# A change to a kernel

A Trainium2 kernel in raw Bass. Each change is traced through the code before it is run; then its result is given, and at the end why.

## The inputs

From the reference program:

~~~python
kernel_name = 'mk_flamingo_gated_d1_seqx_r4_d8b72b'
~~~

The reference program's inputs, by name, type and shape:

~~~text
x: float32 [8, 512, 256]
ctx_1024: float32 [8, 1024, 256]
g_xattn: float32 [1]
g_ffn: float32 [1]
L0_xattn_cos: float32 [1024, 32]
L0_xattn_sin: float32 [1024, 32]
L0_xattn_ln_lat_g: float32 [256]
L0_xattn_ln_lat_b: float32 [256]
L0_xattn_ln_ctx_g: float32 [256]
L0_xattn_ln_ctx_b: float32 [256]
L0_xattn_Wq: float32 [256, 1024]
L0_xattn_Wkv: float32 [256, 2048]
L0_xattn_Wo: float32 [1024, 256]
L0_xattn_bo: float32 [256]
L0_ffn_router_w: float32 [64, 256]
L0_ffn_correction_bias: float32 [64]
L0_ffn_up_w: float32 [64, 256, 128]
L0_ffn_down_w: float32 [64, 128, 256]
L0_ffn_shared_up_w: float32 [256, 512]
L0_ffn_shared_down_w: float32 [512, 256]
~~~

## The kernel

This version passes the check below. Parts that the changes do not touch are left out, as marked.

~~~python
from contextlib import ExitStack
import concourse.bass as bass
from concourse import mybir
ALU = mybir.AluOpType
ACT = mybir.ActivationFunctionType
F32 = mybir.dt.float32
FR = mybir.dt.float32r
P = 128
B, N, S, D = 8, 512, 1024, 256
H, DH = 16, 64
PAIRS = H // 2
NT = N // P
# ... lines 13 to 15 left out
CH = 2 * N
EXP_LO = 1.670170079024566e-05
EXP_HI = 59874.14171519782
SCALE = DH ** -0.5
def f32(ap):
    return ap.bitcast(F32)
class Persistent:
    def __init__(self, nc, ctx):
        def sb(name, shape, dt=F32):
            return ctx.enter_context(nc.sbuf_tensor(name, shape, dt))
        self.ident = sb("ident", [P, P])
        self.x1 = sb("x1", [P, B * NT, D])
        self.cos = sb("cos", [P, ST, DH // 2])
        self.sin = sb("sin", [P, ST, DH // 2])
        self.gain = sb("gain", [P, 2, C2])
        self.shift = sb("shift", [P, 2, C2])
        self.gates = sb("gates", [P, 2])
        self.minus_half = sb("minus_half", [P, NT])
        self.ones = sb("ones", [P, 1])
        self.eps = sb("eps", [P, 1])
def setup(nc, pers, ins, w_dram, wo_dram):
    with ExitStack() as ctx:
        def sb(name, shape, dt=F32):
            return ctx.enter_context(nc.sbuf_tensor(name, shape, dt))
        def sem(name):
            return ctx.enter_context(nc.semaphore(name))
        raw = sb("w_raw", [P, C2, 3, PAIRS, P])
# ... lines 43 to 46 left out
        wq_loaded, wo_loaded, consts_loaded = sem("wq_loaded"), sem("wo_loaded"), sem("consts_loaded")
        hi_done, lo_done, stored = sem("hi_done"), sem("lo_done"), (sem("stored_even"), sem("stored_odd"))
        wo_hi_done, wo_lo_done, wo_stored = sem("wo_hi_done"), sem("wo_lo_done"), sem("wo_stored")
        zeroed, selected = sem("zeroed"), sem("selected")
        block = ctx.enter_context(nc.Block())
        @block.sync
        def _(sp):
# ... lines 54 to 58 left out
            for half in range(2):
                sp.dma_start(wo_raw[half * DH:(half + 1) * DH], ins["Wo"].rearrange("(h d) n -> d h n", d=DH)
                             ).then_inc(wo_loaded, 16)
            for b in range(B):
                sp.dma_start(pers.x1[:, b * NT:(b + 1) * NT, :],
                             ins["x"][b].rearrange("(t p) c -> p t c", p=P)).then_inc(consts_loaded, 16)
            for g in range(PAIRS + 1):
# ... lines 66 to 70 left out
            for j in range(PAIRS):
                for hh in range(2):
                    head = 2 * ((j + 7 - hh) % PAIRS) + hh
                    sp.dma_start(wo_dram[j, :, hh], f32(wo_split[:, head])).then_inc(wo_stored, 16)
            sp.wait_ge(stored[0], 16 * (PAIRS // 2 + 1))
            sp.wait_ge(stored[1], 16 * (PAIRS // 2))
            sp.wait_ge(wo_stored, 16 * H)
            sp.wait_ge(consts_loaded, 16 * B)
        @block.scalar
        def _(act):
            loads = sem("small_loads")
            act.dma_start(pers.cos[:], ins["cos"].rearrange("(t p) d -> p t d", p=P)).then_inc(loads, 16)
            act.dma_start(pers.sin[:], ins["sin"].rearrange("(t p) d -> p t d", p=P)).then_inc(loads, 16)
            for k, who in enumerate(("lat", "ctx")):
                for c in range(C2):
                    act.dma_start(pers.gain[:, k, c:c + 1], ins[f"ln_{who}_g"][c * P:(c + 1) * P].unsqueeze(1)
                                  ).then_inc(loads, 16)
                    act.dma_start(pers.shift[:, k, c:c + 1], ins[f"ln_{who}_b"][c * P:(c + 1) * P].unsqueeze(1)
# ... lines 89 to 92 left out
            act.activation(pers.gates[:], gates_in[:], ACT.Tanh).then_inc(hi_done, 1)
            act.wait_ge(wo_loaded, 32)
            act.activation(wo_split[:, :, 0], wo_raw[:], ACT.Copy).then_inc(wo_hi_done, 1)
        @block.gpsimd
        def _(pool):
            pool.memset(pers.ident[:], 0.0).then_inc(zeroed, 1)
            pool.memset(pers.minus_half[:], -0.5)
            pool.memset(pers.eps[:], EPS)
            pool.memset(pers.ones[:], 1.0).then_inc(zeroed, 1)
            pool.wait_ge(zeroed, 2)
            pool.affine_select(out=pers.ident[:], in_=pers.ident[:], compare_op=ALU.not_equal, fill=1.0,
                               base=0, pattern=[[-1, P]], channel_multiplier=1).then_inc(selected, 1)
            pool.wait_ge(selected, 1)
        @block.vector
        def _(dve):
            hi = sem("w_hi")
            dve.wait_ge(wq_loaded, 16 * 4)
            for g in range(PAIRS + 1):
                pair = g % PAIRS
                if g >= 2:
                    dve.wait_ge(stored[g % 2], 16 * (g // 2))
                def parts(part, c):
                    queries = raw[:, c, 0, pair].rearrange("p (h d) -> p h d", h=2).unsqueeze(2)
                    return ((split[:, g % 2, part, c, 0:2], raw[:, c, 1:3, pair]),
                            (split[:, g % 2, part, c, 2:4].rearrange("p h (r d) -> p h r d", r=2),
                             queries.broadcast_to([P, 2, 2, DH])))
                for c in range(C2):
                    for dst, src in parts(0, c):
                        dve.tensor_copy(dst, src).then_inc(hi, 1)
                dve.wait_ge(hi, 2 * C2 * (g + 1))
                for c in range(C2):
                    for (dst, src), (high, _) in zip(parts(1, c), parts(0, c)):
                        last = dve.tensor_tensor(dst, src, f32(high), ALU.subtract)
                last.then_inc(lo_done, 1)
            dve.wait_ge(wo_hi_done, 1)
            dve.tensor_tensor(wo_split[:, :, 1], wo_raw[:], f32(wo_split[:, :, 0]), ALU.subtract
                              ).then_inc(wo_lo_done, 1)
def attention(nc, pers, ins, w_dram, wo_dram):
    with ExitStack() as ctx:
        def sb(name, shape, dt=F32):
            return ctx.enter_context(nc.sbuf_tensor(name, shape, dt))
        def sem(name):
            return ctx.enter_context(nc.semaphore(name))
        x_nat = sb("x_nat", [P, NT, D])
        stats = sb("stats", [P, NT, 6])
        moments = sb("moments", [P, NT, 2])
        power = sb("power", [P, 3, NT])
        affine = sb("affine", [P, C2, N])
        ctx_t = sb("ctx_t", [P, 2, C2, S], FR)
        lat_t = sb("lat_t", [P, 2, C2, N], FR)
        w = sb("w", [P, 2, 2, C2, 4, P], FR)
        wo = sb("wo", [P, 2, 2, D], FR)
        k_t = sb("k_t", [P, 2, 2, S], FR)
        v = sb("v", [P, 2, ST, 2, P], FR)
        q_t = sb("q_t", [P, 2, 2, 2, N], FR)
        rope_c = sb("rope_c", [P, 2, 2, DH])
        rope_s = sb("rope_s", [P, 2, 2, DH])
        k_rot = sb("k_rot", [P, 2, 2, DH])
        k_nat = sb("k_nat", [P, 2, 2, P], FR)
        e = sb("e", [P, 4, CH])
        e_hi = sb("e_hi", [P, 4, CH], FR)
        e_lo = sb("e_lo", [P, 4, CH], FR)
        e_sum = sb("e_sum", [P, CH])
        e_fold = sb("e_fold", [P, 2, N])
        o_hi = sb("o_hi", [P, 2, N], FR)
        o_lo = sb("o_lo", [P, 2, N], FR)
        settle = sb("settle_a", [P, 1])
        r_den = sb("r_den", [P, 2, NT])
        scores = ctx.enter_context(nc.psum_tensor("scores", [P, 2, CH], F32))
        ps_o = ctx.enter_context(nc.psum_tensor("ps_o", [P, N], F32))
        ps_kv = ctx.enter_context(nc.psum_tensor("ps_kv", [P, N], F32))
        ps_kt = ctx.enter_context(nc.psum_tensor("ps_kt", [P, N], F32))
        ps_y = ctx.enter_context(nc.psum_tensor("ps_y", [P, 2, D], F32))
        DEN = 256
        init = sem("init")
        x_loaded = sem("x_loaded")
        stats_done, rstd_step, rstd_done = sem("stats_done"), sem("rstd_step"), sem("rstd_done")
        normed, turned = sem("normed"), sem("turned")
        t_aff, t_hi, t_lo = sem("t_aff"), sem("t_hi"), sem("t_lo")
        w_loaded, wo_loaded = (sem("w_loaded_even"), sem("w_loaded_odd")), sem("wo_loaded")
        s_scores, s_exp, s_clip, s_ehi, s_elo, s_sum = (sem("s_scores"), sem("s_exp"), sem("s_clip"),
                                                         sem("s_ehi"), sem("s_elo"), sem("s_sum"))
        s_pv, s_ohi, s_olo = sem("s_pv"), sem("s_ohi"), sem("s_olo")
        s_kv, s_m0, s_vhi, s_vlo = sem("s_kv"), sem("s_m0"), sem("s_vhi"), sem("s_vlo")
# ... lines 177 to 191 stand in the diff
                if before:
                    before(b)
                with eng.Fori(0, PAIRS // 2) as i:
                    for jj in range(2):
                        g = b * PAIRS + i * 2 + jj
                        j = i * 2 + jj
                        if per_iteration:
                            per_iteration(g, j, jj)
                        for c in range(8):
                            step(g, jj, c, True, True)
            g = B * PAIRS
            if per_iteration:
# ... lines 204 to 210 stand in the diff
        def _(sp):
            sp.dma_start(f32(w[:, 0]).rearrange("p a c t m -> p (a c t m)"), w_dram[0]).then_inc(w_loaded[0], 16)
            def before(b):
                for half in range(2):
                    sp.wait_ge(turned, 1 + b * 6 + 2 + 2 * half)
                    sp.dma_start(x_nat[:], ins["ctx"][bass.ds(b, 1), half * N:(half + 1) * N, :].rearrange(
                        "a (t p) c -> p (a t) c", p=P)).then_inc(x_loaded, 16)
            def per_iteration(g, j, jj):
                if not (isinstance(g, int)):
                    sp.wait_ge(s_kv, 1 + g * 8)
                    sp.dma_start(f32(w[:, 1 - jj]).rearrange("p a c t m -> p (a c t m)"),
                                 w_dram[bass.ds(j + 1, 1)].rearrange("a p n -> (a p) n")).then_inc(w_loaded[1 - jj], 16)
                sp.wait_ge(s_m2, 1 + g * 6 + 4)
                sp.dma_start(f32(wo[:]), wo_dram[bass.ds(j, 1)].rearrange("a p h k n -> (a p) h k n")).then_inc(wo_loaded, 16)
            loop(sp, (lambda *a: None, before, per_iteration))
            g = B * PAIRS + 1
            sp.wait_ge(s_m2, 1 + 6 * B * PAIRS + 8)
            sp.dma_start(f32(wo[:]), wo_dram[1]).then_inc(wo_loaded, 16)
            sp.wait_ge(w_loaded[0], 16 * (B * PAIRS // 2 + 1))
            sp.wait_ge(w_loaded[1], 16 * (B * PAIRS // 2))
            sp.wait_ge(wo_loaded, 16 * (B * PAIRS + 2))
# ... lines 232 to 237 stand in the diff
                    pe.wait_ge(normed, b * 3 + u + 1)
                    if u:
                        pe.wait_ge(t_aff, b * 6 + 2 * u)
                    else:
                        pe.wait_ge(s_m2, 1 + b * (6 * PAIRS) + 4)
                        pe.wait_ge(s_kte, 1 + b * (8 * PAIRS))
                    for c in range(C2):
                        bank = (ps_kt[:], ps_y[:].rearrange("p a n -> p (a n)"))[c]
                        for t in range(NT):
                            mm = pe.transpose(bank[:, t * P:(t + 1) * P], x_nat[:, t, c * P:(c + 1) * P],
                                              pers.ident[:])
                        mm.then_inc(turned, 1)
            def step(g, jj, c, project, attend):
                att = 1 - jj
                q4 = c % 4
                if c == 0 and project:
                    pe.wait_ge(t_lo, 1 + g // PAIRS * 6 + 6)
                    pe.wait_ge(w_loaded[jj], (g - jj) // 2 * 16 + 16)
                if attend:
                    pe.wait_ge(s_exp, 1 + g * 8 + c)
                    if c == 0:
# ... lines 259 to 265 stand in the diff
                            mm = pe.matmul(scores[:, c % 2, r * N:(r + 1) * N],
# ... lines 267 to 283 stand in the diff
                            mm = pe.matmul(ps_kv[:, 0:2 * P], ctx_t[:, a, cc, c * P:(c + 1) * P],
                                           w[:, jj, bb, cc, 0:2].rearrange("p t m -> p (t m)"),
# ... lines 286 to 306 stand in the diff
                    pe.wait_ge(s_m2, 1 + use + 4)
                    pe.wait_ge(s_olo, g * 2 + (1 if hh else 2))
                    pe.wait_ge(wo_loaded, g * 16 + 16)
                    for i in range(2):
                        t = 2 * half + i
                        for k, (o_part, wpart) in enumerate(((o_hi, 0), (o_hi, 1), (o_lo, 0))):
                            mm = pe.matmul(ps_y[:, i, :], o_part[:, hh, t * P:(t + 1) * P], wo[:, hh, wpart, :],
# ... lines 314 to 323 stand in the diff
                    x4 = (c + 2) % 4
                    hh = ((c + 6) % 8) // 4
                    buf = att if c >= 2 else 1 - att
                    pe.wait_ge(s_elo, 1 + g * 8 + c)
                    if c in (2, 6):
                        pe.wait_ge(s_olo, g * 2 + (1 if c == 2 else 2))
                    for r in range(2):
                        s = 2 * x4 + r
                        for part, e_part in enumerate((e_hi, e_lo)):
                            mm = pe.matmul(ps_o[:], v[:, buf, s, hh, :], e_part[:, x4, r * N:(r + 1) * N],
                                           start=(x4 == 0 and r == 0 and part == 0),
                                           stop=(x4 == 3 and r == 1 and part == 1))
                    mm.then_inc(s_pv, 1)
                if c == 7:
                    project_out(0, 1, base + 5)
            loop(pe, (step, before, None))
        @block.scalar
        def _(act):
            act.wait_ge(init, 1)
            def before(b):
                for u in range(3):
                    dst = (lat_t[:, 0], ctx_t[:, 0, :, 0:N], ctx_t[:, 0, :, N:S])[u]
                    for c in range(C2):
                        act.wait_ge(t_aff, b * 6 + 2 * u + c + 1)
                        act.activation(dst[:, c], affine[:, c], ACT.Copy).then_inc(t_hi, 1)
            def step(g, jj, c, project, attend):
                if attend or c == 0:
# ... lines 351 to 381 stand in the diff
            for k, t in enumerate((v[:, 0], v[:, 1], k_t[:, 1], q_t[:, 1], k_nat[:, 1], e_hi[:, 2:4], e_lo[:, 2:4])):
                n = len(t.shape) - 1
                names = "abcd"[:n]
                flat = f32(t).rearrange(f"p {' '.join(names)} -> p ({' '.join(names)})") if n > 1 else f32(t)
                pool.memset(flat, 0.0)
            pool.memset(e[:], 1.0)
            pool.memset(e_fold[:], 1.0)
# ... lines 389 to 398 stand in the diff
                def do(out, in0, in1, op):
                    nonlocal k
                    pool.tensor_tensor(out, in0, in1, op).then_inc(rstd_step, 1)
                    k += 1
                    pool.wait_ge(rstd_step, b * 8 + k)
                var = moments[:, :, 1]
                a, r, rr = power[:, 0], power[:, 1], power[:, 2]
                eps = pers.eps[:].broadcast_to([P, NT])
                for u in range(3):
                    pool.wait_ge(stats_done, b * 3 + u + 1)
                    do(a, var, eps, ALU.add)
                    if u:
                        pool.tensor_tensor(rr, a, pers.minus_half[:], ALU.pow).then_inc(rstd_done, 1)
                    else:
                        do(rr, a, pers.minus_half[:], ALU.pow)
                        do(r, rr, rr, ALU.mult)
                        do(r, r, var, ALU.mult)
                        do(r, r, eps, ALU.add)
# ... lines 417 to 437 stand in the diff
        def _(dve):
            dve.wait_ge(init, 1)
            half_cols = DH // 2
            def before(b):
                for u in range(3):
                    if u == 0:
                        src = pers.x1[:, bass.ds(b * NT, NT), :]
                        dve.wait_ge(turned, 1 + b * 6)
                    else:
                        src = x_nat[:]
                        dve.wait_ge(x_loaded, b * 32 + 16 * u)
                    for t in range(NT):
                        dve.bn_stats(stats[:, t], src[:, t]).then_inc(bn_done, 1)
                    dve.wait_ge(bn_done, b * 12 + 4 * u + 4)
                    dve.memset(settle[:], 0.0)
                    for t in range(NT):
                        st = dve.bn_aggr(moments[:, t], stats[:, t])
                    st.then_inc(stats_done, 1)
                    dve.wait_ge(stats_done, b * 3 + u + 1)
                    dve.wait_ge(rstd_done, b * 3 + u + 1)
                    for t in range(NT):
                        st = dve.tensor_scalar(x_nat[:, t], src[:, t], moments[:, t, 0:1], power[:, 2, t:t + 1],
                                               ALU.subtract, ALU.mult)
                    st.then_inc(normed, 1)
                    dst = (lat_t, ctx_t[:, :, :, 0:N], ctx_t[:, :, :, N:S])[u]
                    k = 0 if u == 0 else 1
                    for c in range(C2):
                        bank = (ps_kt[:], ps_y[:].rearrange("p a n -> p (a n)"))[c]
                        dve.wait_ge(turned, 1 + b * 6 + 2 * u + c + 1)
                        dve.wait_ge(t_lo, 1 + b * 6 + 2 * u)
                        dve.tensor_scalar(affine[:, c], bank, pers.gain[:, k, c:c + 1], pers.shift[:, k, c:c + 1],
                                          ALU.mult, ALU.add).then_inc(t_aff, 1)
                    for c in range(C2):
# ... lines 471 to 500 stand in the diff
                        row = x1_row(g, hh, t)
# ... lines 502 to 533 stand in the diff
TG = 2 * N
GT = TG // P
NE = E_R + E_S
ROUTE_SCALE = 2.5
TAKEN = -3.0e38
def ffn(nc, pers, ins, out):
    groups = B * N // TG
    with ExitStack() as ctx:
        def sb(name, shape, dt=F32):
            return ctx.enter_context(nc.sbuf_tensor(name, shape, dt))
        def sem(name):
            return ctx.enter_context(nc.semaphore(name))
        bo = sb("bo", [P, D])
        bias = sb("bias", [P, E_R])
        router = sb("router", [E_R, D])
        router_t = sb("router_t", [P, C2, E_R])
        earlier = sb("earlier", [P, GROUPS_R, GROUPS_R])
        pick = sb("pick", [P, E_R])
# ... lines 552 to 574 left out
        act_r = sb("act_r", [P, 2, N])
        act_g = sb("act_g", [P, 2, N])
        g_hi = sb("g_hi", [P, 2, N], FR)
        g_lo = sb("g_lo", [P, 2, N], FR)
# ... lines 579 to 583 left out
        ps_h = ctx.enter_context(nc.psum_tensor("ps_h", [P, 2, N], F32))
        ps_c = ctx.enter_context(nc.psum_tensor("ps_c", [P, 2, N], F32))
        ps_acc = ctx.enter_context(nc.psum_tensor("ps_acc", [P, C2, 2, N], F32))
        loaded, made, turned_w = sem("f_loaded"), sem("f_made"), sem("turned_w")
        router_done, gbo_done, pick_done = sem("router_done"), sem("gbo_done"), sem("pick_done")
        link, var_done, rstd_step, rstd_done = sem("link"), sem("var_done"), sem("f_rstd_step"), sem("f_rstd_done")
        x_normed, x_turned, x_copied, x_high, x_low = (sem("x_normed"), sem("x_turned"), sem("x_copied"),
                                                       sem("x_high"), sem("x_low"))
        logits_done, tanh_done, gates_done, gates_turned, gates_t_done = (
            sem("logits_done"), sem("tanh_done"), sem("gates_done"), sem("gates_turned"), sem("gates_t_done"))
        up_loaded = [sem("up_loaded_even"), sem("up_loaded_odd")]
        dn_loaded = [sem("dn_loaded_even"), sem("dn_loaded_odd")]
        up_hi, up_lo, dn_hi, dn_lo, sel_done = sem("up_hi"), sem("up_lo"), sem("dn_hi"), sem("dn_lo"), sem("sel_done")
        s_up, s_dn, s_relu, s_u, s_g, s_ghi, s_glo = (sem("s_up"), sem("s_dn"), sem("s_relu"), sem("s_u"),
                                                      sem("s_g"), sem("s_ghi"), sem("s_glo"))
        y_copied, y_turned, y_added, out_stored = sem("y_copied"), sem("y_turned"), sem("y_added"), sem("out_stored")
# ... lines 600 to 613 left out
        def _(sp):
# ... lines 615 to 629 left out
            def visit(g, x, e, static):
                par = x % 2 if isinstance(x, int) else (-1 - static) % 2
                base = g * NE + x
                if not is_last(static, 2):
                    sp.wait_ge(up_lo, base + 1)
                    nxt = (x + 2, None) if static in (0, 1) else (None, (e if e is not None else x - E_S) + 2)
                    load_up(*nxt, par)
                if not is_last(static, 1):
                    if static != 0:
                        sp.wait_ge(dn_lo, 1 + base)
# ... lines 640 to 652 left out
        def _(pool):
            for counted in (out_stored, y_added, dn_lo):
                pool.sem_inc(counted, 1)
            pool.tensor_tensor(f32(pick[:]), pers.ident[:, 0:E_R], pers.ident[:, E_R:P], ALU.add).then_inc(made, 1)
            pool.memset(earlier[:], 1.0).then_inc(made, 1)
            pool.wait_ge(made, 2)
            pool.affine_select(out=earlier[:], in_=earlier[:], compare_op=ALU.is_gt, fill=0.0, base=0,
                               pattern=[[1, GROUPS_R], [-1, GROUPS_R]], channel_multiplier=0).then_inc(made, 1)
            pool.wait_ge(made, 3)
            def choose(e, par):
                pool.tensor_tensor(pool_settle[:], pers.ones[:], pers.ones[:], ALU.mult)
                src = pick[:, e:e + 1] if isinstance(e, int) else pick[:, bass.ds(e, 1)]
                pool.tensor_copy(sel[:, par], src.broadcast_to([P, P])).then_inc(sel_done, 1)
            def visit(g, x, e, static):
                par = x % 2 if isinstance(x, int) else (-1 - static) % 2
                base = g * NE + x
                if not is_last(static, 1):
                    pool.wait_ge(up_hi, base + 2)
                    pool.tensor_tensor(up_w[:, 1 - par, 1], up_raw[:, 1 - par], f32(up_w[:, 1 - par, 0]),
                                       ALU.subtract).then_inc(up_lo, 1)
                    if static not in (0, 1, 2):
                        nxt = (e if e is not None else x - E_S) + 1
                        pool.wait_ge(s_up, base * 2)
                        choose(nxt, 1 - par)
                pool.wait_ge(dn_hi, base + 1)
                pool.tensor_tensor(dn_w[:, par, 1], dn_raw[:, par], f32(dn_w[:, par, 0]), ALU.subtract
                                   ).then_inc(dn_lo, 1)
            with pool.Fori(0, groups) as g:
                pool.wait_ge(var_done, g + 1)
                pool.tensor_tensor(rstd[:, 0], moments[:, :, 1], pers.eps[:].broadcast_to([P, GT]), ALU.add
# ... lines 683 to 686 left out
                pool.tensor_tensor(up_w[:, 0, 1], up_raw[:, 0], f32(up_w[:, 0, 0]), ALU.subtract).then_inc(up_lo, 1)
                experts(pool, visit)(g)
        @block.tensor
        def _(pe):
            pe.wait_ge(loaded, 48)
            for c in range(C2):
                mm = pe.transpose(ps_c[:, 0, c * E_R:(c + 1) * E_R], router[:, c * P:(c + 1) * P],
                                  pers.ident[0:E_R, 0:E_R])
            mm.then_inc(turned_w, 1)
            def down(g, base, par, static, n, last):
                pe.wait_ge(s_glo, base * 2 + n + 1)
                if n == 0:
                    pe.wait_ge(dn_lo, 1 + base + 1)
                first = static == 0
                for m in range(C2):
                    for k, (wp, gp) in enumerate(((0, g_hi), (0, g_lo), (1, g_hi))):
                        mm = pe.matmul(ps_acc[:, m, n], dn_w[:, par, wp, m * P:(m + 1) * P], gp[:, n],
                                       start=(first and k == 0), stop=(last and k == 2))
                mm.then_inc(s_dn, 1)
            def visit(g, x, e, static):
                par = x % 2 if isinstance(x, int) else (-1 - static) % 2
                base = g * NE + x
                for n in range(2):
                    if n == 0:
                        pe.wait_ge(up_lo, base + 1)
                        if e is not None:
                            pe.wait_ge(sel_done, g * E_R + e + 1)
                    if static != 0:
                        pe.wait_ge(s_relu, base * 2 + n - 1)
                    k = 0
                    for c in range(C2):
                        for wp, xp in ((0, 0), (0, 1), (1, 0)):
                            mm = pe.matmul(ps_h[:, n], up_w[:, par, wp, c], x_t[:, xp, c, n * N:(n + 1) * N],
                                           start=(k == 0), stop=(k == 5))
                            k += 1
                    if e is not None:
                        if static != E_S and not (isinstance(e, int) and e == 0):
                            pe.wait_ge(s_u, g * (2 * E_R) + e * 2 + n + 1)
                        mm = pe.matmul(ps_c[:, n], sel[:, par], gate_t[:, n * N:(n + 1) * N], start=True, stop=True)
                    mm.then_inc(s_up, 1)
                    if static != 0:
                        down(g, base - 1, 1 - par, (static - 1 if static >= 0 else 99), n, False)
            with pe.Fori(0, groups) as g:
# ... lines 730 to 734 left out
                for c in range(C2):
                    for n in range(2):
                        for t in range(GT // 2):
                            mm = pe.transpose(ps_acc[:, c, n, t * P:(t + 1) * P],
                                              x_nat[:, n * (GT // 2) + t, c * P:(c + 1) * P], pers.ident[:])
                        mm.then_inc(x_turned, 1)
                pe.wait_ge(x_copied, g * 4 + 4)
                for t in range(GT):
                    for c in range(C2):
                        mm = pe.matmul(ps_c[:, 0, t * E_R:(t + 1) * E_R], x_f[:, c, t * P:(t + 1) * P],
                                       router_t[:, c], start=(c == 0), stop=(c == C2 - 1))
                mm.then_inc(logits_done, 1)
                pe.wait_ge(gates_done, g + 1)
                for n in range(2):
                    for t in range(GT // 2):
                        mm = pe.transpose(ps_h[:, n, t * P:(t + 1) * P],
                                          f32(gate_parts[:, n * (GT // 2) + t]).rearrange("p k e -> p (k e)"),
                                          pers.ident[:])
                    mm.then_inc(gates_turned, 1)
# ... lines 754 to 759 left out
                for t in range(GT):
                    bank = ps_acc[:, t // 4, (t % 4) // 2]
                    for c in range(C2):
                        o = ((t % 2) * C2 + c) * P
                        mm = pe.transpose(bank[:, o:o + P], y_t[:, c, t * P:(t + 1) * P], pers.ident[:])
                    mm.then_inc(y_turned, 1)
        @block.scalar
        def _(act):
# ... lines 768 to 770 left out
            def high(g, base, n, first):
                act.wait_ge(s_g, base * 2 + n + 1)
                if not first:
                    act.wait_ge(s_dn, base * 2 + n - 1)
                act.activation(g_hi[:, n], act_g[:, n], ACT.Copy).then_inc(s_ghi, 1)
            def visit(g, x, e, static):
                par = x % 2 if isinstance(x, int) else (-1 - static) % 2
                base = g * NE + x
                half = (x // 2) if isinstance(x, int) else None
                for n in range(2):
                    act.wait_ge(s_up, base * 2 + n + 1)
                    if static != 0:
                        act.wait_ge(s_g, base * 2 + n - 1)
                    act.activation(act_r[:, n], ps_h[:, n], ACT.Relu).then_inc(s_relu, 1)
                    if n == 0:
                        if static != 0:
                            high(g, base - 1, 1, static == 1)
                        if not is_last(static, 1):
                            act.wait_ge(up_loaded[1 - par], (g * (NE // 2) + (x + 1 - (1 - par)) // 2) * 16 + 16)
                            if static != 0:
                                act.wait_ge(s_up, base * 2)
                            act.activation(up_w[:, 1 - par, 0], up_raw[:, 1 - par], ACT.Copy).then_inc(up_hi, 1)
                        act.wait_ge(dn_loaded[par], (g * (NE // 2) + (x - par) // 2) * 16 + 16)
                        if static not in (0, 1):
                            act.wait_ge(s_dn, base * 2 - 2)
                        act.activation(dn_w[:, par, 0], dn_raw[:, par], ACT.Copy).then_inc(dn_hi, 1)
                    else:
                        high(g, base, 0, static == 0)
            with act.Fori(0, groups) as g:
                for c in range(C2):
                    for n in range(2):
                        act.wait_ge(x_turned, g * 4 + 2 * c + n + 1)
                        act.activation(x_f[:, c, n * N:(n + 1) * N], ps_acc[:, c, n], ACT.Copy).then_inc(x_copied, 1)
# ... lines 804 to 812 left out
                act.activation(up_w[:, 0, 0], up_raw[:, 0], ACT.Copy).then_inc(up_hi, 1)
                for n in range(2):
                    act.wait_ge(gates_turned, g * 2 + n + 1)
                    act.activation(gate_t[:, n * N:(n + 1) * N], ps_h[:, n], ACT.Copy).then_inc(gates_t_done, 1)
# ... lines 817 to 819 left out
                for c in range(C2):
                    for n in range(2):
                        act.activation(y_t[:, c, n * N:(n + 1) * N], ps_acc[:, c, n], ACT.Copy,
                                       scale=pers.gates[:, 1:2]).then_inc(y_copied, 1)
        @block.vector
        def _(dve):
# ... lines 826 to 828 left out
            dve.tensor_scalar(bo[:], bo[:], pers.gates[:, 0:1], None, ALU.mult).then_inc(gbo_done, 1)
            dve.wait_ge(gbo_done, 2)
            def low(base, n):
                dve.wait_ge(s_ghi, base * 2 + n + 1)
                dve.tensor_tensor(g_lo[:, n], act_g[:, n], f32(g_hi[:, n]), ALU.subtract).then_inc(s_glo, 1)
            def visit(g, x, e, static):
                base = g * NE + x
                for n in range(2):
                    dve.wait_ge(s_relu, base * 2 + n + 1)
# ... lines 838 to 944 left out
        pers = Persistent(nc, ctx)
# ... lines 946 to 962 left out
~~~

## The check

Each version is built for the chip and then run in the instruction-level simulator with its race detector on. The run must end, and the outputs must be finite and agree with the reference within bounds. A version can fail by a data race, a semaphore race, a deadlock, NaN or inf, wrong values, a read of memory that it has not written, or a refusal by the build. The simulator fills memory that was never written with NaN and refuses most reads of bytes that still belong to an earlier tile. The race detector takes semaphore waits and drains, with what follows from them, as order. Queue order serves between TensorE's matmuls and transposes, except in the row-tile case below; on another engine it does not order a compute instruction's write after an earlier compute instruction's read, whatever the distance. It also counts as data races, when nothing orders them, two engines on one PSUM bank and 32-partition quadrant, reads included; two matmuls from different row tiles of one tiling mode into one bank and quadrant; and two Pool instructions in which different Q7 cores both read or both write the same 16 partitions, the cores being counted from each operand's start partition. A wait on an engine's compute instruction covers its earlier compute instructions. Most reads of SBUF or PSUM bytes last written under another tensor's name are refused, padding included.

## Change 1, to the kernel above

~~~diff
--- before.py
+++ after.py
@@ -177,15 +177,11 @@
         s_rope, s_rot, s_khi, s_klo, s_kt, s_kte = (sem("s_rope"), sem("s_rot"), sem("s_khi"), sem("s_klo"),
                                                     sem("s_kt"), sem("s_kte"))
         s_q, s_qhi, s_den, s_y, s_m2 = sem("s_q"), sem("s_qhi"), sem("s_den"), sem("s_y"), sem("s_m2")
-        bn_done = sem("bn_done")
-        KV_USE = [0, 1, 3, 4, 5, 6, 8, 9]
-        DEN_USE = {2: 2, 6: 7}
-        Q_USE = {0: 0, 1: 1}
+        bn_done, s_rden, s_gate = sem("bn_done"), sem("s_rden"), sem("s_gate")
+        DEN_HEAD = {2: 1, 6: 0}
+        QUERIES = {0: 0, 2: 1}
+        OUT = {4: (1, 0), 5: (1, 1)}
         SUM_FREE = [1, 1, 2, 3]
-        def den_use(g, c, project, attend):
-            if project:
-                return g * 10 + DEN_USE[c]
-            return B * PAIRS * 10 + ((c == 6) if attend else 2)
         def loop(eng, tail):
             step, before, per_iteration = tail
             with eng.Fori(0, B) as b:
@@ -204,7 +200,7 @@
                 per_iteration(g, 0, 0)
             for c in range(8):
                 step(g, 0, c, False, True)
-            for c in range(5):
+            for c in range(6):
                 step(g + 1, 1, c, False, False)
         block = ctx.enter_context(nc.Block())
         @block.sync
@@ -232,6 +228,7 @@
         @block.tensor
         def _(pe):
             pe.wait_ge(init, 1)
+            pe.matmul(ps_kv[:], v[:, 1, 0, 0, :], q_t[:, 1, 0, 0, :], start=True, stop=True)
             pe.matmul(ps_o[:], v[:, 1, 0, 0, :], q_t[:, 1, 0, 0, :], start=True, stop=False)
             def before(b):
                 for u in range(3):
@@ -259,7 +256,7 @@
                         pe.wait_ge(s_m2, 1 + g * 6)
                         pe.wait_ge(s_kte, 1 + g * 8)
                     if c == 3:
-                        pe.wait_ge(s_kte, 1 + g * 8 + 1)
+                        pe.wait_ge(s_kte, 1 + g * 8 + 2)
                     for r in range(2):
                         s = 2 * q4 + r
                         for part in range(2):
@@ -267,17 +264,8 @@
                                            k_t[:, att, c // 4, s * P:(s + 1) * P],
                                            q_t[:, att, c // 4, part, :], start=(part == 0), stop=(part == 1))
                     mm.then_inc(s_scores, 1)
-                if c in DEN_USE:
-                    hh = 1 if c == 2 else 0
-                    if attend or c == 2:
-                        pe.wait_ge(s_m0, 1 + den_use(g, c, project, attend))
-                        pe.wait_ge(s_sum, g * 8 + (4 if c == 2 else 8))
-                        for t in range(NT):
-                            mm = pe.matmul(ps_kv[:, DEN + t:DEN + t + 1], e_fold[:, hh, t * P:(t + 1) * P],
-                                           pers.ones[:], start=True, stop=True)
-                        mm.then_inc(s_den, 1)
                 if project:
-                    pe.wait_ge(s_m0, 1 + g * 10 + KV_USE[c])
+                    pe.wait_ge(s_m0, 1 + g * 8 + c + 1)
                     k = 0
                     for cc in range(C2):
                         for a, bb in ((0, 0), (0, 1), (1, 0)):
@@ -286,21 +274,32 @@
                                            start=(k == 0), stop=(k == 5))
                             k += 1
                     mm.then_inc(s_kv, 1)
-                if project or (attend and c == 0):
-                    buf = jj if c else 1 - jj
+                turn = project or (attend and c < 2)
+                if turn or c in DEN_HEAD:
+                    if turn:
+                        pe.wait_ge(s_kte, 1 + g * 8 + c)
+                    if turn and (c + 7) % 8 in DEN_HEAD:
+                        pe.wait_ge(s_rden, g * 2 + (1 if c == 3 else 2))
+                if c in DEN_HEAD and (attend or c == 2):
+                    hh = DEN_HEAD[c]
+                    pe.wait_ge(s_sum, g * 8 + (4 if c == 2 else 8))
+                    for t in range(NT):
+                        mm = pe.matmul(ps_kt[:, DEN + t:DEN + t + 1], e_fold[:, hh, t * P:(t + 1) * P],
+                                       pers.ones[:], start=True, stop=True)
+                    mm.then_inc(s_den, 1)
+                if turn:
                     pe.wait_ge(s_klo, 1 + g * 8 + c)
-                    pe.wait_ge(s_kte, 1 + g * 8 + c)
                     for hh in range(2):
-                        mm = pe.transpose(ps_kt[:, hh * P:(hh + 1) * P], f32(k_nat[:, (c + 1) % 2, hh]), pers.ident[:])
+                        mm = pe.transpose(ps_kt[:, hh * P:(hh + 1) * P], f32(k_nat[:, c % 2, hh]), pers.ident[:])
                     mm.then_inc(s_kt, 1)
-                if project and c in Q_USE:
-                    pe.wait_ge(s_m2, 1 + g * 6 + 4 + Q_USE[c])
+                if project and c in QUERIES:
+                    head = QUERIES[c]
+                    pe.wait_ge(s_m2, 1 + g * 6 + 4 + head)
                     k = 0
                     for cc in range(C2):
                         for a, bb in ((0, 0), (0, 1), (1, 0)):
-                            wq = w[:, jj, bb, cc, 2 + c]
-                            mm = pe.matmul(ps_y[:].rearrange("p a n -> p (a n)"), wq, lat_t[:, a, cc, :],
-                                           start=(k == 0), stop=(k == 5))
+                            mm = pe.matmul(ps_y[:].rearrange("p a n -> p (a n)"), w[:, jj, bb, cc, 2 + head],
+                                           lat_t[:, a, cc, :], start=(k == 0), stop=(k == 5))
                             k += 1
                     mm.then_inc(s_q, 1)
                 def project_out(hh, half, use):
@@ -314,10 +313,8 @@
                                            start=(k == 0), stop=(k == 2))
                     mm.then_inc(s_y, 1)
                 base = g * 6 if project else B * PAIRS * 6 - 2 + (0 if attend else 4)
-                if c == 3:
-                    project_out(1, 0, base + 2)
-                if c == 4:
-                    project_out(1, 1, base + 3)
+                if c in OUT:
+                    project_out(*OUT[c], base + 2 + OUT[c][1])
                 if c == 7:
                     project_out(0, 0, base + 4)
                 if attend or c < 2:
@@ -351,31 +348,33 @@
                     act.wait_ge(s_clip, 1 + g * 8 + c)
                     act.wait_ge(s_pv, 1 + g * 8 + c)
                     act.activation(e_hi[:, (c + 3) % 4], e[:, (c + 3) % 4], ACT.Copy).then_inc(s_ehi, 1)
-                if c in (2, 6) and (attend or c == 2):
-                    hh = 1 if c == 2 else 0
+                if c in DEN_HEAD and (attend or c == 2):
+                    hh = DEN_HEAD[c]
                     act.wait_ge(s_pv, 1 + g * 8 + c + 2)
                     act.activation(o_hi[:, hh], ps_o[:], ACT.Copy).then_inc(s_ohi, 1)
+                if project and c - 1 in QUERIES:
+                    head = QUERIES[c - 1]
+                    act.wait_ge(s_q, g * 2 + head + 1)
+                    act.activation(q_t[:, jj, head, 0], ps_y[:].rearrange("p a n -> p (a n)"), ACT.Copy
+                                   ).then_inc(s_qhi, 1)
+                if attend:
+                    act.wait_ge(s_scores, g * 8 + c + 1)
+                    act.wait_ge(s_sum, g * 8 + 4 * (c // 4) + SUM_FREE[c % 4])
+                    act.activation(e[:, c % 4], scores[:, c % 2], ACT.Exp, scale=SCALE).then_inc(s_exp, 1)
                 if project:
                     act.wait_ge(s_kv, 1 + g * 8 + c + 1)
                     act.activation(v[:, jj, c, :, 0:DH], ps_kv[:, P:2 * P].rearrange("p (h d) -> p h d", h=2),
                                    ACT.Copy).then_inc(s_vhi, 1)
-                if project or (attend and c == 0):
-                    buf = jj if c else 1 - jj
-                    s = (c + 7) % 8
+                if project or (attend and c < 2):
+                    buf = jj if c >= 2 else 1 - jj
+                    s = (c + 6) % 8
                     act.wait_ge(s_kt, g * 8 + c + 1)
                     act.activation(k_t[:, buf, :, s * P:(s + 1) * P],
                                    ps_kt[:, 0:2 * P].rearrange("p (h n) -> p h n", h=2), ACT.Copy).then_inc(s_kte, 1)
-                if project and c in Q_USE:
-                    act.wait_ge(s_q, g * 2 + c + 1)
-                    act.activation(q_t[:, jj, c, 0], ps_y[:].rearrange("p a n -> p (a n)"), ACT.Copy).then_inc(s_qhi, 1)
-                if attend:
-                    act.wait_ge(s_scores, g * 8 + c + 1)
-                    act.wait_ge(s_sum, g * 8 + 4 * (c // 4) + SUM_FREE[c % 4])
-                    act.wait_ge(s_elo, 1 + g * 8 + c + 0)
-                    act.activation(e[:, c % 4], scores[:, c % 2], ACT.Exp, scale=SCALE).then_inc(s_exp, 1)
-                if project:
+                if project or (attend and c == 0):
                     act.wait_ge(s_rot, g * 8 + c + 1)
-                    act.activation(k_nat[:, c % 2, :, 0:DH], k_rot[:, c % 2], ACT.Copy).then_inc(s_khi, 1)
+                    act.activation(k_nat[:, (c + 1) % 2, :, 0:DH], k_rot[:, (c + 1) % 2], ACT.Copy
+                                   ).then_inc(s_khi, 1)
             loop(act, (step, before, None))
         @block.gpsimd
         def _(pool):
@@ -389,10 +388,10 @@
             pool.memset(e_sum[:], 0.0).then_inc(init, 1)
             pool.wait_ge(init, 1)
             pool.sem_inc(s_pv, 2 + 1)
-            pool.sem_inc(s_sum, 4)
+            pool.sem_inc(s_sum, 2)
             pool.sem_inc(s_exp, 1 + 1)
             pool.sem_inc(s_m2, 4 + 1)
-            for counted in (s_clip, s_elo, t_lo, turned, s_klo, s_kte, s_m0, s_kv):
+            for counted in (s_clip, s_elo, t_lo, turned, s_klo, s_kte, s_m0, s_kv, s_vhi):
                 pool.sem_inc(counted, 1)
             def before(b):
                 k = 0
@@ -417,21 +416,22 @@
                         do(r, r, pers.minus_half[:], ALU.pow)
                         pool.tensor_tensor(rr, r, rr, ALU.mult).then_inc(rstd_done, 1)
             def step(g, jj, c, project, attend):
-                if project:
+                if project or (attend and c == 0):
+                    buf = (c + 1) % 2
                     pool.wait_ge(s_rope, g * 8 + c + 1)
-                    pool.tensor_tensor(k_rot[:, c % 2, :, 0:DH // 2], rope_c[:, c % 2, :, 0:DH // 2],
-                                       rope_s[:, c % 2, :, DH // 2:DH], ALU.subtract)
-                    pool.tensor_tensor(k_rot[:, c % 2, :, DH // 2:DH], rope_c[:, c % 2, :, DH // 2:DH],
-                                       rope_s[:, c % 2, :, 0:DH // 2], ALU.add).then_inc(s_rot, 1)
-                q = c % 4
-                if attend and q:
-                    head = g * 8 + 4 * (c // 4) + 4
-                    pool.wait_ge(s_clip, 1 + g * 8 + c + 1)
+                    pool.tensor_tensor(k_rot[:, buf, :, 0:DH // 2], rope_c[:, buf, :, 0:DH // 2],
+                                       rope_s[:, buf, :, DH // 2:DH], ALU.subtract)
+                    pool.tensor_tensor(k_rot[:, buf, :, DH // 2:DH], rope_c[:, buf, :, DH // 2:DH],
+                                       rope_s[:, buf, :, 0:DH // 2], ALU.add).then_inc(s_rot, 1)
+                q = (c + 3) % 4
+                if q and (attend or c == 0):
+                    head = g * 8 + (0 if c == 0 else 4 if c < 5 else 8)
+                    pool.wait_ge(s_clip, 1 + g * 8 + c)
                     pool.wait_ge(s_sum, head + q - 1)
                     pool.tensor_tensor(e_sum[:], e[:, 0] if q == 1 else e_sum[:], e[:, q], ALU.add).then_inc(s_sum, 1)
                     if q == 3:
                         pool.wait_ge(s_sum, head + 3)
-                        pool.tensor_tensor(e_fold[:, c // 4], e_sum[:, 0:N], e_sum[:, N:2 * N], ALU.add
+                        pool.tensor_tensor(e_fold[:, 0 if c == 4 else 1], e_sum[:, 0:N], e_sum[:, N:2 * N], ALU.add
                                            ).then_inc(s_sum, 1)
             loop(pool, (step, before, None))
         @block.vector
@@ -471,30 +471,50 @@
                         dve.wait_ge(t_hi, b * 6 + 2 * u + c + 1)
                         dve.tensor_tensor(dst[:, 1, c], affine[:, c], f32(dst[:, 0, c]), ALU.subtract).then_inc(t_lo, 1)
             def step(g, jj, c, project, attend):
+                if project or (attend and c == 0):
+                    buf = (c + 1) % 2
+                    tile = (c + 7) % 8
+                    vbuf = jj if c else 1 - jj
+                    dve.wait_ge(s_vhi, 1 + g * 8 + c)
+                    keys = ps_kv[:, 0:P].rearrange("p (a d) -> p a d", d=half_cols)
+                    for table, dst in ((pers.cos, rope_c), (pers.sin, rope_s)):
+                        last = dve.tensor_tensor(dst[:, buf].rearrange("p h (k d) -> p (h k) d", k=2), keys,
+                                                 table[:, tile].unsqueeze(1).broadcast_to([P, 4, half_cols]), ALU.mult)
+                    last.then_inc(s_rope, 1)
+                    dve.tensor_tensor(v[:, vbuf, tile, :, DH:P], ps_kv[:, P:2 * P].rearrange("p (h d) -> p h d", h=2),
+                                      f32(v[:, vbuf, tile, :, 0:DH]), ALU.subtract).then_inc(s_m0, 1)
+                if c in DEN_HEAD and (attend or c == 2):
+                    hh = DEN_HEAD[c]
+                    dve.wait_ge(s_ohi, g * 2 + (1 if c == 2 else 2))
+                    dve.tensor_tensor(o_lo[:, hh], ps_o[:], f32(o_hi[:, hh]), ALU.subtract).then_inc(s_olo, 1)
+                if project and c - 1 in QUERIES:
+                    head = QUERIES[c - 1]
+                    dve.wait_ge(s_qhi, g * 2 + head + 1)
+                    dve.tensor_tensor(q_t[:, jj, head, 1], ps_y[:].rearrange("p a n -> p (a n)"),
+                                      f32(q_t[:, jj, head, 0]), ALU.subtract).then_inc(s_m2, 1)
                 if attend or c == 0:
                     x4 = (c + 3) % 4
                     dve.wait_ge(s_ehi, g * 8 + c + 1)
                     dve.tensor_tensor(e_lo[:, x4], e[:, x4], f32(e_hi[:, x4]), ALU.subtract).then_inc(s_elo, 1)
-                if c in (2, 6) and (attend or c == 2):
-                    hh = 1 if c == 2 else 0
-                    dve.wait_ge(s_ohi, g * 2 + (1 if c == 2 else 2))
-                    dve.tensor_tensor(o_lo[:, hh], ps_o[:], f32(o_hi[:, hh]), ALU.subtract).then_inc(s_olo, 1)
-                    dve.wait_ge(s_den, g * 2 + (1 if c == 2 else 2))
-                    dve.reciprocal(r_den[:, hh], ps_kv[:, DEN:DEN + NT]).then_inc(s_m0, 1)
-                if project:
-                    dve.wait_ge(s_vhi, g * 8 + c + 1)
-                    keys = ps_kv[:, 0:P].rearrange("p (a d) -> p a d", d=half_cols)
-                    for table, dst in ((pers.cos, rope_c), (pers.sin, rope_s)):
-                        last = dve.tensor_tensor(dst[:, c % 2].rearrange("p h (k d) -> p (h k) d", k=2), keys,
-                                                 table[:, c].unsqueeze(1).broadcast_to([P, 4, half_cols]), ALU.mult)
-                    last.then_inc(s_rope, 1)
-                    dve.tensor_tensor(v[:, jj, c, :, DH:P], ps_kv[:, P:2 * P].rearrange("p (h d) -> p h d", h=2),
-                                      f32(v[:, jj, c, :, 0:DH]), ALU.subtract).then_inc(s_m0, 1)
-                if project and c in Q_USE:
-                    dve.wait_ge(s_qhi, g * 2 + c + 1)
-                    dve.tensor_tensor(q_t[:, jj, c, 1], ps_y[:].rearrange("p a n -> p (a n)"),
-                                      f32(q_t[:, jj, c, 0]), ALU.subtract).then_inc(s_m2, 1)
-                def add_out(hh, half, n_y, slot):
+                if attend:
+                    dve.wait_ge(s_exp, 1 + g * 8 + c + 2)
+                    dve.tensor_scalar(e[:, c % 4], e[:, c % 4], EXP_HI, EXP_LO, ALU.min, ALU.max).then_inc(s_clip, 1)
+                if project or (attend and c == 0):
+                    buf = (c + 1) % 2
+                    dve.wait_ge(s_khi, g * 8 + c + 1)
+                    dve.tensor_tensor(k_nat[:, buf, :, DH:P], k_rot[:, buf], f32(k_nat[:, buf, :, 0:DH]),
+                                      ALU.subtract).then_inc(s_klo, 1)
+                if c in DEN_HEAD and (attend or c == 2):
+                    hh = DEN_HEAD[c]
+                    n = g * 2 + (1 if c == 2 else 2)
+                    dve.wait_ge(s_den, n)
+                    if project:
+                        dve.wait_ge(s_kte, 1 + g * 8 + c + 1)
+                    dve.reciprocal(r_den[:, hh], ps_kt[:, DEN:DEN + NT]).then_inc(s_rden, 1)
+                    dve.wait_ge(s_rden, n)
+                    dve.tensor_scalar(r_gate[:, hh], r_den[:, hh], pers.gates[:, 0:1], None, ALU.mult
+                                      ).then_inc(s_gate, 1)
+                def add_out(hh, half, n_y):
                     dve.wait_ge(s_y, n_y)
                     for i in range(2):
                         t = 2 * half + i
@@ -502,32 +522,20 @@
                         last = dve.scalar_tensor_tensor(out=row, in0=ps_y[:, i, :], scalar=r_gate[:, hh, t:t + 1],
                                                         in1=row, op0=ALU.mult, op1=ALU.add)
                     last.then_inc(s_m2, 1)
-                if c in (3, 7) and (attend or c == 3):
-                    hh = 1 if c == 3 else 0
-                    dve.wait_ge(s_m0, 1 + den_use(g, 2 if c == 3 else 6, project, attend) + 1)
-                    dve.tensor_scalar(r_gate[:, hh], r_den[:, hh], pers.gates[:, 0:1], None, ALU.mult).then_inc(s_gate, 1)
-                    dve.wait_ge(s_gate, g * 2 + (1 if c == 3 else 2))
-                if c == 3:
-                    add_out(1, 0, g * 4 + 1, c)
-                if c == 4:
-                    add_out(1, 1, g * 4 + 2, c)
-                if attend:
-                    dve.wait_ge(s_exp, 1 + g * 8 + c + 2)
-                    dve.tensor_scalar(e[:, c % 4], e[:, c % 4], EXP_HI, EXP_LO, ALU.min, ALU.max).then_inc(s_clip, 1)
-                if project:
-                    dve.wait_ge(s_khi, g * 8 + c + 1)
-                    dve.tensor_tensor(k_nat[:, c % 2, :, DH:P], k_rot[:, c % 2], f32(k_nat[:, c % 2, :, 0:DH]),
-                                      ALU.subtract).then_inc(s_klo, 1)
+                if c in OUT:
+                    if c == 4:
+                        dve.wait_ge(s_gate, g * 2 + 1)
+                    add_out(*OUT[c], g * 4 + 1 + OUT[c][1])
                 if c == 7:
-                    add_out(0, 0, g * 4 + 3, c)
-                    add_out(0, 1, g * 4 + 4, c)
+                    dve.wait_ge(s_gate, g * 2 + 2)
+                    add_out(0, 0, g * 4 + 3)
+                    add_out(0, 1, g * 4 + 4)
             def x1_row(g, hh, t):
                 batch = ((g + (7 if hh == 0 else 6)) // PAIRS + B - 1) % B
                 if isinstance(batch, int):
                     return pers.x1[:, batch * NT + t, :]
                 return pers.x1[:, bass.ds(batch * NT + t, 1), :].rearrange("p a n -> p (a n)")
             r_gate = sb("r_gate", [P, 2, NT])
-            s_gate = sem("s_gate")
             loop(dve, (step, before, None))
 E_R, E_S = 64, 4
 GROUPS_R, PER_G, TOP_G, TOP_K = 8, 8, 4, 8
~~~

### Trace

1. Hunks in order.
- Names: `s_rden` and `s_gate` become semaphores here. `KV_USE`, `DEN_USE`, `Q_USE` and `den_use` go. `DEN_HEAD`, `QUERIES` and `OUT` come.
- `loop`: the tail runs `range(6)` instead of `range(5)`.
- PE start: a zero matmul into `ps_kv`.
- PE scores: the wait at c == 3 on `s_kte` goes from `+1` to `+2`.
- PE projection: the denominator moves from `ps_kv` to `ps_kt` columns 256 to 259. The `s_m0` wait becomes `1 + g * 8 + c + 1` in place of the `KV_USE` form.
- PE turn: it runs for `project or (attend and c < 2)` and reads `k_nat[:, c % 2]` instead of `(c + 1) % 2`. Queries move to c = 0 and 2, and output projections to c = 4 and 5.
- ACT: reordered. `k_t` tile is `(c + 6) % 8`, `k_nat` slot is `(c + 1) % 2`, and the `s_elo` wait before Exp is removed.
- Pool start: `s_sum` starts at 2 instead of 4, and `s_vhi` starts at 1.
- Pool step: `k_rot` slot is `(c + 1) % 2`, and sums lag one step.
- DVE: rope and V low part lag one step. The reciprocal reads `ps_kt`, the gate product follows it at once, and `add_out` loses an argument.

2. PE start. Does DVE's first `ps_kv` read follow the zero matmul? DVE at g = 0, c = 0 waits only `s_vhi >= 1`, which Pool's `sem_inc` meets. Before that, `before(0)` on DVE runs `dve.wait_ge(turned, ...)` up to the value that PE's transposes give, and those come after the zero matmul on PE. A wait on an engine's compute instruction covers its earlier compute instructions, so the read is ordered. The operands `v[:, 1]` and `q_t[:, 1]` are memset before `init`, so they are written.

3. DVE projection use at g = 0, c = 0: `buf = 1`, `tile = 7`, `vbuf = 1`. It reads `ps_kv` (zeros) and `v[:, 1, 7, :, 0:DH]` (memset), and writes `rope_c[:, 1]`, `rope_s[:, 1]` and the low part of `v`. The increment takes `s_m0` from 1 to 2. PE's `s_m0` wait needs care here: the diff line reads `1 + g * 8 + c + 1`, which is 2 at c = 0. DVE supplies 2 from its dummy pass before any projection, so there is no cycle: that pass waits only `s_vhi >= 1`.

4. The K chain at c = 0. Pool waits `s_rope >= 1` and writes `k_rot[:, 1]`. ACT waits `s_rot >= 1` and writes `k_nat[:, 1, :, 0:DH]`. DVE waits `s_khi >= 1` and writes `k_nat[:, 1, :, DH:P]`, which takes `s_klo` from 1 to 2. At c = 1 the same chain writes slot `(1 + 1) % 2 = 0`, which takes `s_klo` to 3.

5. The PE turn at g = 0, c = 0. `turn` is true because `project` is true. The waits are `s_kte >= 1` and `s_klo >= 1`, and both start at 1. The read is `f32(k_nat[:, c % 2, hh])`, which is slot 0. Who has written slot 0 by then? The chain of step 4 writes slot 1 at c = 0 and reaches slot 0 only at c = 1.

6. Could the initialisation close it? The Pool memset list is printed and unchanged: `(v[:, 0], v[:, 1], k_t[:, 1], q_t[:, 1], k_nat[:, 1], e_hi[:, 2:4], e_lo[:, 2:4])`. It names `k_nat[:, 1]`, the slot the old turn read at c = 0 through `(c + 1) % 2`. No printed line of `attention` writes `k_nat[:, 0]` before c = 1. Slot 0 is read with no writer.

7. Can PE reach that read? At c = 0 the earlier waits are `t_lo >= 7` (met after `before(0)`), `w_loaded[0] >= 16` (sync's first load), `s_exp >= 1` against a start of 2, `s_m2 >= 1` against 5, `s_kte >= 1` against 1, and `s_m0 >= 2`, given by DVE in step 3. All are met, so the transposes run on every schedule.

8. What do the bytes hold? Ahead of `k_nat` in `attention` stand `x_nat` to `k_rot`: 4096 + 176 + 4096 + 16384 + 8192 + 16384 + 4096 + 16384 + 16384 + 16384 + 3072 = 105648 bytes per partition. The setup buffers, by their use, are `raw` 24576, `split` 16384, `wo_raw` 16384 and `wo_split` 32768, about 90 KB, though the declarations of the last three are left out. If both scopes start at the same base, slot 0 lies past them and was never written. If they did overlap, the bytes would carry another tensor's name. Either case is a read of bytes that `k_nat` has not written.

9. What follows from it. A PE transpose is a matmul with identity, as the Trainium skill states, so it puts the unwritten values into `ps_kt`. ACT copies them into `k_t[:, 1, :, 768:896]` (`s = 6`, `buf = 1`). Scores at c = 3 and c = 7 of g = 0 take those keys. Unless a read on the way is refused, the filler NaN would reach `scores` and Exp, later than the read itself.

10. Sums: does the start of 2 hold? At c = 0 Pool has q = 3, head = 0: `s_sum >= 2` is met, the add gives 3, and the fold gives 4. PE's denominator at c = 2 needs 4, which is there. At c = 2, q = 1, head = 4 needs 4. The counts fit.

11. The removed `s_elo` wait before Exp: `e_lo` for slot c % 4 is computed on DVE three steps earlier. ACT's own `s_clip >= 1 + g * 8 + c` covers the clip of step c - 1, which is later on DVE, so that read is ordered.

12. Denominators in `ps_kt`: at c = 2, DVE waits `s_den` and, while projecting, `s_kte >= 1 + g * 8 + 3`, so ACT's copy and PE's transposes have ended before `reciprocal` uses the bank. PE's turn at c = 3 waits `s_rden`. The bank is kept apart. In the tail, c = 6 has no turn of its own.

13. Ranking: the slot-0 read is certain and happens in the first step of the first pair, before any later-trip hazard. The forecast is a refusal or detection of a read of unwritten memory, with NaN on the way as the other possible report of the same fault.

Verdict before the run: it reads memory that it has not written, or goes out of bounds (chance of passing: 4 in 100).

### Result

The version produced NaN or inf.

~~~text
NonfiniteError: ps_kt has 32768 nan elements, 100%
~~~

## Trying a fix

Steps 5, 6 and 9 found it: the 32768 NaN in `ps_kt` are 128 × 256 transposed elements of unwritten `k_nat[:, 0]`; the memset must cover that slot. Separately, step 12 missed the attention-only tail: at c == 2 the denominator lacks an `s_kte` wait on ACT's c == 1 copy.

~~~diff
--- before.py
+++ after.py
@@ -277,5 +277,5 @@
                 turn = project or (attend and c < 2)
                 if turn or c in DEN_HEAD:
-                    if turn:
+                    if turn or (attend and c == 2):
                         pe.wait_ge(s_kte, 1 + g * 8 + c)
                     if turn and (c + 7) % 8 in DEN_HEAD:
@@ -379,5 +379,5 @@
         @block.gpsimd
         def _(pool):
-            for k, t in enumerate((v[:, 0], v[:, 1], k_t[:, 1], q_t[:, 1], k_nat[:, 1], e_hi[:, 2:4], e_lo[:, 2:4])):
+            for k, t in enumerate((v[:, 0], v[:, 1], k_t[:, 1], q_t[:, 1], k_nat[:, 0], e_hi[:, 2:4], e_lo[:, 2:4])):
                 n = len(t.shape) - 1
                 names = "abcd"[:n]
~~~

Slot 0 is zeroed before `init`, and slot 1 is fully written by the c = 0 chain before the turn at c = 1, so neither is read unwritten. The added tail wait asks for 1 + g * 8 + 2, exactly what ACT supplies at c = 0 and 1, from scores and transposes already issued, so it adds no cycle. The remaining risk is another ordering fault in the shifted pipeline that the NaN hid; the counts traced leave it modest. Chance of passing: 86 in 100.

The patched version passed the check.

The pass bears out both edits together. No run had the memset hunk or the tail wait alone, so the wait is unproven by a run; the patched version was not run on a chip. The memset cures the unwritten read, and the wait adds order that the code otherwise lacks. Clearing both `k_nat` slots would also serve.

## Why change 1 failed

The deciding rule comes from the check's statement that never-written memory holds NaN. Before the change the turn read `(c + 1) % 2`, slot 1 at c = 0, which the Pool memset list cleared ahead of `init`.

The tail has a second fault, under the check's rule that two engines on one PSUM bank and quadrant race unless waits order them; the Trainium skill's PSUM page asks for the same guard. At g = B * PAIRS, c = 2, PE's `s_exp` wait is met by the Exp of c = 0, and `s_sum` by Pool's c = 0 sums. Neither covers ACT's copy out of `ps_kt` at c = 1. Before the change the denominator used `ps_kv`, so it did not share that copy's bank.

On a chip the slot would hold leftover bits. Finite ones would meet the zeroed `v`, while a NaN pattern could spread; neither the code nor a skill page settles which (not run).

The trace in hindsight. Steps 5 and 6 decided the reported failure, which took the form that step 13 put second.

Step 12 is false in "The bank is kept apart." With B * PAIRS = 64, c = 2 at g = 64 has no `turn`, just like c = 6, and the version before the patch had no `s_kte` wait there ahead of the denominator matmuls. The patched version adds that wait; its pass agrees with this reading but does not prove it, since no run showed the race by itself.

Step 8 leaned on left-out declarations. The NaN settles its doubt: no earlier tensor had filled slot 0.

To carry over. When a pipeline change flips a double buffer's parity or adds a lag step, recheck which slot the first trip reads before its producer has run, and that the start-up memsets name that slot. Where work moves to another PSUM bank, recheck the tail steps too, since a wait guarded by a flag may be absent there.
